# First full version of the DLRM tower: embedding gather and transposition, pairwise bilinear interaction, and the three-layer top network, with hand-placed semaphores on all five engines

A Trainium2 kernel in raw Bass, reviewed for correctness before it was run.

## The reference

~~~python
import numpy as np
import jax
import jax.numpy as jnp
def _softmax(x, axis=-1):
    return jax.nn.softmax(x, axis=axis)
def _gelu(x):
    return jax.nn.gelu(x, approximate=True)
def _silu(x):
    return jax.nn.silu(x)
def _sigmoid(x):
    return jax.nn.sigmoid(x)
def _layernorm(x, axis=-1, eps=1e-05):
    m = jnp.mean(x, axis=axis, keepdims=True)
    v = jnp.var(x, axis=axis, keepdims=True)
    return (x - m) / jnp.sqrt(v + eps)
def _scatter_add(tgt, idx, src, axis=0):
    return tgt.at[idx].add(src)
def _segment_sum(src, seg, n):
    return jax.ops.segment_sum(src, seg, n)
kernel_name = 'mk_dlrm_tower_d1_rec_r8_d90431'
def setup_inputs(seed: int=0):
    np.random.seed(seed)
    _w = jnp.asarray
    def _rec_inputs():
        import jax
        import jax.numpy as jnp
        _tk = jax.random.key(seed)
        dense_ctx = jax.random.normal(jax.random.fold_in(_tk, 190), (1024, 16), jnp.float32)
        ids = jnp.stack([jax.random.randint(jax.random.fold_in(_tk, 200 + f), (1024,), 0, v, jnp.int32) for f, v in enumerate([125000, 1000, 125000, 12500, 125000, 12500, 1250, 1000, 12500, 1000, 12500, 1000, 12500, 1250, 1250, 12500, 12500, 1000, 12500, 1250, 1250, 1000, 1250, 1250, 1250, 1250, 1000, 1000, 1000, 1000, 1000, 1000])], axis=1)
        tbl_0 = 0.05 * jax.random.normal(jax.random.fold_in(_tk, 500 + 0), (125000, 64), jnp.float32)
        tbl_1 = 0.05 * jax.random.normal(jax.random.fold_in(_tk, 500 + 1), (1000, 64), jnp.float32)
        tbl_2 = 0.05 * jax.random.normal(jax.random.fold_in(_tk, 500 + 2), (125000, 64), jnp.float32)
        tbl_3 = 0.05 * jax.random.normal(jax.random.fold_in(_tk, 500 + 3), (12500, 64), jnp.float32)
        tbl_4 = 0.05 * jax.random.normal(jax.random.fold_in(_tk, 500 + 4), (125000, 64), jnp.float32)
        tbl_5 = 0.05 * jax.random.normal(jax.random.fold_in(_tk, 500 + 5), (12500, 64), jnp.float32)
        tbl_6 = 0.05 * jax.random.normal(jax.random.fold_in(_tk, 500 + 6), (1250, 64), jnp.float32)
        tbl_7 = 0.05 * jax.random.normal(jax.random.fold_in(_tk, 500 + 7), (1000, 64), jnp.float32)
        tbl_8 = 0.05 * jax.random.normal(jax.random.fold_in(_tk, 500 + 8), (12500, 64), jnp.float32)
        tbl_9 = 0.05 * jax.random.normal(jax.random.fold_in(_tk, 500 + 9), (1000, 64), jnp.float32)
        tbl_10 = 0.05 * jax.random.normal(jax.random.fold_in(_tk, 500 + 10), (12500, 64), jnp.float32)
        tbl_11 = 0.05 * jax.random.normal(jax.random.fold_in(_tk, 500 + 11), (1000, 64), jnp.float32)
        tbl_12 = 0.05 * jax.random.normal(jax.random.fold_in(_tk, 500 + 12), (12500, 64), jnp.float32)
        tbl_13 = 0.05 * jax.random.normal(jax.random.fold_in(_tk, 500 + 13), (1250, 64), jnp.float32)
        tbl_14 = 0.05 * jax.random.normal(jax.random.fold_in(_tk, 500 + 14), (1250, 64), jnp.float32)
        tbl_15 = 0.05 * jax.random.normal(jax.random.fold_in(_tk, 500 + 15), (12500, 64), jnp.float32)
        tbl_16 = 0.05 * jax.random.normal(jax.random.fold_in(_tk, 500 + 16), (12500, 64), jnp.float32)
        tbl_17 = 0.05 * jax.random.normal(jax.random.fold_in(_tk, 500 + 17), (1000, 64), jnp.float32)
        tbl_18 = 0.05 * jax.random.normal(jax.random.fold_in(_tk, 500 + 18), (12500, 64), jnp.float32)
        tbl_19 = 0.05 * jax.random.normal(jax.random.fold_in(_tk, 500 + 19), (1250, 64), jnp.float32)
        tbl_20 = 0.05 * jax.random.normal(jax.random.fold_in(_tk, 500 + 20), (1250, 64), jnp.float32)
        tbl_21 = 0.05 * jax.random.normal(jax.random.fold_in(_tk, 500 + 21), (1000, 64), jnp.float32)
        tbl_22 = 0.05 * jax.random.normal(jax.random.fold_in(_tk, 500 + 22), (1250, 64), jnp.float32)
        tbl_23 = 0.05 * jax.random.normal(jax.random.fold_in(_tk, 500 + 23), (1250, 64), jnp.float32)
        tbl_24 = 0.05 * jax.random.normal(jax.random.fold_in(_tk, 500 + 24), (1250, 64), jnp.float32)
        tbl_25 = 0.05 * jax.random.normal(jax.random.fold_in(_tk, 500 + 25), (1250, 64), jnp.float32)
        tbl_26 = 0.05 * jax.random.normal(jax.random.fold_in(_tk, 500 + 26), (1000, 64), jnp.float32)
        tbl_27 = 0.05 * jax.random.normal(jax.random.fold_in(_tk, 500 + 27), (1000, 64), jnp.float32)
        tbl_28 = 0.05 * jax.random.normal(jax.random.fold_in(_tk, 500 + 28), (1000, 64), jnp.float32)
        tbl_29 = 0.05 * jax.random.normal(jax.random.fold_in(_tk, 500 + 29), (1000, 64), jnp.float32)
        tbl_30 = 0.05 * jax.random.normal(jax.random.fold_in(_tk, 500 + 30), (1000, 64), jnp.float32)
        tbl_31 = 0.05 * jax.random.normal(jax.random.fold_in(_tk, 500 + 31), (1000, 64), jnp.float32)
        _rk = jax.random.fold_in(_tk, 7)
        W_top1 = 0.0441942 * jax.random.normal(jax.random.fold_in(_tk, 801), (512, 512), jnp.float32)
        W_top2 = 0.0441942 * jax.random.normal(jax.random.fold_in(_tk, 802), (512, 256), jnp.float32)
        W_top3 = 0.0625 * jax.random.normal(jax.random.fold_in(_tk, 803), (256, 1), jnp.float32)
        b_top1 = jnp.zeros((512,), jnp.float32)
        b_top2 = jnp.zeros((256,), jnp.float32)
        return (dense_ctx, ids, tbl_0, tbl_1, tbl_2, tbl_3, tbl_4, tbl_5, tbl_6, tbl_7, tbl_8, tbl_9, tbl_10, tbl_11, tbl_12, tbl_13, tbl_14, tbl_15, tbl_16, tbl_17, tbl_18, tbl_19, tbl_20, tbl_21, tbl_22, tbl_23, tbl_24, tbl_25, tbl_26, tbl_27, tbl_28, tbl_29, tbl_30, tbl_31, W_top1, b_top1, W_top2, b_top2, W_top3)
    dense_ctx, ids, tbl_0, tbl_1, tbl_2, tbl_3, tbl_4, tbl_5, tbl_6, tbl_7, tbl_8, tbl_9, tbl_10, tbl_11, tbl_12, tbl_13, tbl_14, tbl_15, tbl_16, tbl_17, tbl_18, tbl_19, tbl_20, tbl_21, tbl_22, tbl_23, tbl_24, tbl_25, tbl_26, tbl_27, tbl_28, tbl_29, tbl_30, tbl_31, W_top1, b_top1, W_top2, b_top2, W_top3 = _rec_inputs()
    def _L0_rec_setup():
        import jax, jax.numpy as jnp
        import numpy as np
        key = jax.random.key(seed)
        k1, k2 = jax.random.split(key)
        B, F, D = (512, 32, 64)
        P = F * (F - 1) // 2
        x = jax.random.normal(k1, (B, F, D), dtype=jnp.float32)
        W = jax.random.normal(k2, (P, D, D), dtype=jnp.float32) * (1.0 / np.sqrt(D))
        return {'x': x, 'W': W}
    _L0_rec_all = _L0_rec_setup()
    _L0_rec_in = {k: v for k, v in _L0_rec_all.items() if k in ('W',)}
    del _L0_rec_all
    return {'dense_ctx': dense_ctx, 'ids': ids, 'tbl_0': tbl_0, 'tbl_1': tbl_1, 'tbl_2': tbl_2, 'tbl_3': tbl_3, 'tbl_4': tbl_4, 'tbl_5': tbl_5, 'tbl_6': tbl_6, 'tbl_7': tbl_7, 'tbl_8': tbl_8, 'tbl_9': tbl_9, 'tbl_10': tbl_10, 'tbl_11': tbl_11, 'tbl_12': tbl_12, 'tbl_13': tbl_13, 'tbl_14': tbl_14, 'tbl_15': tbl_15, 'tbl_16': tbl_16, 'tbl_17': tbl_17, 'tbl_18': tbl_18, 'tbl_19': tbl_19, 'tbl_20': tbl_20, 'tbl_21': tbl_21, 'tbl_22': tbl_22, 'tbl_23': tbl_23, 'tbl_24': tbl_24, 'tbl_25': tbl_25, 'tbl_26': tbl_26, 'tbl_27': tbl_27, 'tbl_28': tbl_28, 'tbl_29': tbl_29, 'tbl_30': tbl_30, 'tbl_31': tbl_31, 'W_top1': W_top1, 'b_top1': b_top1, 'W_top2': W_top2, 'b_top2': b_top2, 'W_top3': W_top3, 'L0_rec_W': _L0_rec_in['W']}
def reference(dense_ctx, ids, tbl_0, tbl_1, tbl_2, tbl_3, tbl_4, tbl_5, tbl_6, tbl_7, tbl_8, tbl_9, tbl_10, tbl_11, tbl_12, tbl_13, tbl_14, tbl_15, tbl_16, tbl_17, tbl_18, tbl_19, tbl_20, tbl_21, tbl_22, tbl_23, tbl_24, tbl_25, tbl_26, tbl_27, tbl_28, tbl_29, tbl_30, tbl_31, W_top1, b_top1, W_top2, b_top2, W_top3, L0_rec_W):
    import jax
    import jax.numpy as jnp
    def _L0_rec_ref(x, W):
        import jax, jax.numpy as jnp
        import numpy as np
        F = x.shape[1]
        idx_i, idx_j = np.triu_indices(F, k=1)
        xi = x[:, idx_i, :]
        xj = x[:, idx_j, :]
        left = jnp.einsum('bpd,pde->bpe', xi, W)
        out = jnp.sum(left * xj, axis=-1)
        return out
    e = jnp.stack([tbl_0[ids[:, 0]], tbl_1[ids[:, 1]], tbl_2[ids[:, 2]], tbl_3[ids[:, 3]], tbl_4[ids[:, 4]], tbl_5[ids[:, 5]], tbl_6[ids[:, 6]], tbl_7[ids[:, 7]], tbl_8[ids[:, 8]], tbl_9[ids[:, 9]], tbl_10[ids[:, 10]], tbl_11[ids[:, 11]], tbl_12[ids[:, 12]], tbl_13[ids[:, 13]], tbl_14[ids[:, 14]], tbl_15[ids[:, 15]], tbl_16[ids[:, 16]], tbl_17[ids[:, 17]], tbl_18[ids[:, 18]], tbl_19[ids[:, 19]], tbl_20[ids[:, 20]], tbl_21[ids[:, 21]], tbl_22[ids[:, 22]], tbl_23[ids[:, 23]], tbl_24[ids[:, 24]], tbl_25[ids[:, 25]], tbl_26[ids[:, 26]], tbl_27[ids[:, 27]], tbl_28[ids[:, 28]], tbl_29[ids[:, 29]], tbl_30[ids[:, 30]], tbl_31[ids[:, 31]]], axis=1)
    z = _L0_rec_ref(e, L0_rec_W)
    z = z.reshape(z.shape[0], -1)
    h = jnp.concatenate([z, dense_ctx], axis=1)
    h = jnp.maximum(h @ W_top1 + b_top1, 0.0)
    h = jnp.maximum(h @ W_top2 + b_top2, 0.0)
    y = h @ W_top3
    return y
_drawn_inputs = setup_inputs
def setup_inputs(seed=0):
    import zlib
    import numpy as np
    out = dict(_drawn_inputs(seed))
    spreads = {'b_top1': (0.0, 0.1), 'b_top2': (0.0, 0.1)}
    factors = {}
    for name, (base, spread) in spreads.items():
        noise = np.random.default_rng([zlib.crc32(name.encode()), seed]).standard_normal(out[name].shape)
        drawn = base * np.exp(spread * noise) if base else spread * noise
        out[name] = jnp.asarray(drawn.astype(out[name].dtype))
    for name, factor in factors.items():
        out[name] = (out[name] * factor).astype(out[name].dtype)
    return out
~~~

## The kernel

A first version; none has passed the check yet.

The kernel gathers 32 embedding fields for two halves of 512 rows, transposes two fields at a time into `xT`, and keeps all 496 bilinear weights resident in `Wsb`. Each step multiplies one field pair's weights on TensorE and forms the product with the partner fields on VectorE. A sliding 0/1 matrix `pick` then sums 64-partition halves into chosen rows of `zacc`. The resulting order of z is arbitrary, so `W_top1` is loaded with its rows permuted to match and zeros in unused rows. The top network runs on the transposed layout after each half, reusing the PSUM ring.

~~~python
import concourse.bass as bass
from concourse import mybir
from contextlib import ExitStack
FP32 = mybir.dt.float32
INT32 = mybir.dt.int32
ALU = mybir.AluOpType
ACT = mybir.ActivationFunctionType
BATCH, FIELDS, DIM, DENSE = 1024, 32, 64, 16
PAIRS = FIELDS * (FIELDS - 1) // 2
HID1, HID2 = 512, 256
PART = 128
HALF = 512
HALVES = BATCH // HALF
TILES = HALF // PART
LEVELS = FIELDS // 2
KT = 4
STEPS = [(m, mp) for m in reversed(range(LEVELS)) for mp in range(m, LEVELS)]
NS = len(STEPS)
COL = {step: PART * n for n, step in enumerate(STEPS)}
BLOCKS = []
for n, (m, mp) in enumerate(STEPS):
    BLOCKS += [(n, 0)] if mp == m else [(n, 0), (n, 1)]
GROUP = 4
GROUPS = len(BLOCKS) // GROUP
GROUPS_PER_KT = GROUPS // KT
LAG = 2
LRING, PRING, XRING = 3, 5, 4
LAST_BLOCK_OF_STEP = {s: b for b, (s, _) in enumerate(BLOCKS)}
def pair_row(i, j):
    return i * (2 * FIELDS - i - 1) // 2 + j - i - 1
def groups_after(s):
    done = s - LAG
    return [g for g in range(GROUPS) if BLOCKS[GROUP * g + GROUP - 1][0] == done]
def groups_left():
    return [g for g in range(GROUPS) if BLOCKS[GROUP * g + GROUP - 1][0] > NS - 1 - LAG]
def transposes_after(m, mp):
    return mp == max(m, LEVELS - 2)
def place(block):
    g = block // GROUP
    return g // GROUPS_PER_KT, 32 * (block % GROUP) + 2 * (g % GROUPS_PER_KT)
def top1_runs():
    runs = {}
    singles = []
    for b, (s, side) in enumerate(BLOCKS):
        m, mp = STEPS[s]
        kt, part = place(b)
        if m == mp:
            singles.append((kt, part + 1, pair_row(2 * m, 2 * m + 1), 0))
            continue
        runs.setdefault((2 * m + side, kt, b % GROUP), []).append((part, pair_row(2 * m + side, 2 * mp)))
    out = []
    for (_, kt, _), rows in runs.items():
        at = 0
        for n in range(1, len(rows) + 1):
            if n == len(rows) or rows[n][0] != rows[n - 1][0] + 2 or rows[n][1] != rows[n - 1][1] + 4:
                out.append((kt, *rows[at], n - at))
                at = n
    return out + singles
def build(nc, dense_ctx, ids, tables, W_top1, b_top1, W_top2, b_top2, W_top3, W, y):
    ctx = ExitStack()
    with ctx:
        def sb(name, shape, dt=FP32):
            return ctx.enter_context(nc.sbuf_tensor(name, shape, dt))
        def sem(name):
            return ctx.enter_context(nc.semaphore(name))
        ids_sb = sb("ids_sb", [PART, BATCH // PART, FIELDS], INT32)
        dense_sb = sb("dense_sb", [PART, BATCH // PART, DENSE])
        rows = sb("rows", [PART, XRING, TILES, 2 * DIM])
        xT = sb("xT", [PART, HALVES, LEVELS, HALF])
        Wsb = sb("Wsb", [PART, NS * PART])
        prod = sb("prod", [PART, PRING, 2, HALF])
        w1 = sb("w1", [PART, KT, HID1])
        w1d = sb("w1d", [DENSE, HID1])
        w2 = sb("w2", [PART, HID1 // PART, HID2])
        w3 = sb("w3", [PART, HID2 // PART])
        b1 = sb("b1", [PART, HID1 // PART])
        b2 = sb("b2", [PART, HID2 // PART])
        zT = sb("zT", [PART, KT, HALF])
        denseT = sb("denseT", [DENSE, HALVES, HALF])
        h1T = sb("h1T", [PART, HID1 // PART, HALF])
        h2T = sb("h2T", [PART, HID2 // PART, HALF])
        ysb = sb("ysb", [1, HALVES, HALF])
        ident = sb("ident", [PART, PART])
        pick = sb("pick", [PART, 62])
        left = ctx.enter_context(nc.psum_tensor("left", [PART, LRING, 2, HALF], FP32))
        zacc = ctx.enter_context(nc.psum_tensor("zacc", [PART, HALF], FP32))
        xps = ctx.enter_context(nc.psum_tensor("xps", [PART, HALF], FP32))
        ids_in = sem("ids_in")
        dense_in = sem("dense_in")
        consts_in = sem("consts_in")
        w1_in = sem("w1_in")
        w1_zeroed = sem("w1_zeroed")
        w_zeroed = sem("w_zeroed")
        w_in = [sem(f"w_in{m}") for m in range(LEVELS)]
        rows_in = [sem(f"rows_in{r}") for r in range(XRING)]
        ident_zeroed = sem("ident_zeroed")
        ident_made = sem("ident_made")
        pick_zeroed = sem("pick_zeroed")
        pick_made = sem("pick_made")
        x_transposed = sem("x_transposed")
        x_ready = sem("x_ready")
        dense_transposed = sem("dense_transposed")
        dense_ready = sem("dense_ready")
        left_ready = sem("left_ready")
        prod_ready = sem("prod_ready")
        groups_summed = sem("groups_summed")
        z_ready = sem("z_ready")
        h1_summed = sem("h1_summed")
        h1_ready = sem("h1_ready")
        h2_summed = sem("h2_summed")
        h2_ready = sem("h2_ready")
        y_summed = sem("y_summed")
        y_ready = sem("y_ready")
        y_out = sem("y_out")
        runs = top1_runs()
        block = ctx.enter_context(nc.Block())
        @block.sync
        def _(sp):
            sp.dma_start(ids_sb[:, :, :], ids.rearrange("(t p) f -> p t f", p=PART)).then_inc(ids_in, 16)
            sp.dma_start(dense_sb[:, :, :], dense_ctx.rearrange("(t p) k -> p t k", p=PART)).then_inc(dense_in, 16)
            for m in reversed(range(LEVELS)):
                col = COL[(m, m)]
                for side in range(2):
                    i = 2 * m + side
                    n = FIELDS - 1 - i
                    if n == 0:
                        continue
                    at = col + (DIM if side == 0 else PART)
                    sp.dma_start(
                        Wsb[DIM * side:DIM * side + DIM, at:at + n * DIM].rearrange("d (p e) -> d p e", e=DIM),
                        W[pair_row(i, i + 1):pair_row(i, i + 1) + n, :, :].rearrange("p d e -> d p e"),
                    ).then_inc(w_in[m], 16)
            sp.wait_ge(w1_zeroed, 1)
            for kt, part, row, n in runs:
                if n == 0:
                    dst, src = w1[part:part + 1, kt, :], W_top1[row:row + 1, :]
                    sp.dma_start(dst, src).then_inc(w1_in, 16)
                else:
                    for two in range(2):
                        src = W_top1[row + two:row + two + 4 * (n - 1) + 1:4, :]
                        dst = w1[part + two:part + two + 2 * (n - 1) + 1:2, kt, :]
                        sp.dma_start(dst, src).then_inc(w1_in, 16)
            sp.dma_start(w1d[:, :], W_top1[PAIRS:PAIRS + DENSE, :]).then_inc(consts_in, 16)
            sp.dma_start(w2[:, :, :], W_top2.rearrange("(k p) n -> p k n", p=PART)).then_inc(consts_in, 16)
            sp.dma_start(w3[:, :], W_top3.rearrange("(k p) n -> p (k n)", p=PART),
                         allow_slow_non_contiguous=True).then_inc(consts_in, 16)
            sp.dma_start(b1[:, :], b_top1.rearrange("(k p) -> p k", p=PART),
                         allow_slow_non_contiguous=True).then_inc(consts_in, 16)
            sp.dma_start(b2[:, :], b_top2.rearrange("(k p) -> p k", p=PART),
                         allow_slow_non_contiguous=True).then_inc(consts_in, 16)
            for h in range(HALVES):
                sp.wait_ge(y_ready, h + 1)
                sp.dma_start(y[HALF * h:HALF * h + HALF, :].rearrange("b n -> n b"), ysb[0:1, h, :]).then_inc(y_out, 16)
            sp.wait_ge(y_out, 16 * HALVES)
        @block.gpsimd
        def _(pool):
            nc.gpsimd.memset(ident[:, :], 0.0).then_inc(ident_zeroed, 1)
            pool.wait_ge(ident_zeroed, 1)
            nc.gpsimd.affine_select(out=ident[:, :], in_=ident[:, :], compare_op=ALU.not_equal, fill=1.0,
                                    base=0, pattern=[[-1, PART]], channel_multiplier=1).then_inc(ident_made, 1)
            pool.wait_ge(ids_in, 16)
            for h in range(HALVES):
                for m in reversed(range(LEVELS)):
                    n = LEVELS * h + LEVELS - 1 - m
                    if n >= XRING:
                        pool.wait_ge(x_transposed, n - XRING + 1)
                    for t in range(TILES):
                        for side in range(2):
                            f = 2 * m + side
                            nc.gpsimd.indirect_dma_start(
                                rows[:, n % XRING, t, DIM * side:DIM * side + DIM], None, tables[f][:, :],
                                bass.IndirectOffsetOnAxis(ap=ids_sb[:, TILES * h + t, f:f + 1], axis=0),
                            ).then_inc(rows_in[n % XRING], 16)
        @block.tensor
        def _(pe):
            def transpose_level(n):
                pe.wait_ge(rows_in[n % XRING], 16 * 2 * TILES * (n // XRING + 1))
                if n == 0:
                    pe.wait_ge(ident_made, 1)
                    pe.wait_ge(dense_ready, HALVES)
                else:
                    pe.wait_ge(x_ready, n)
                for t in range(TILES):
                    last = nc.tensor.transpose(xps[:, PART * t:PART * t + PART], rows[:, n % XRING, t, :], ident[:, :])
                last.then_inc(x_transposed, 1)
            def sum_group(h, g):
                part, k = g // GROUPS_PER_KT, g % GROUPS_PER_KT
                pe.wait_ge(prod_ready, NS * h + BLOCKS[GROUP * g + GROUP - 1][0] + 1)
                if k == 0 and KT * h + part > 0:
                    pe.wait_ge(z_ready, KT * h + part)
                for q in range(GROUP):
                    s, side = BLOCKS[GROUP * g + q]
                    last = nc.tensor.matmul(zacc[32 * q:32 * q + 32, :], pick[:, 30 - 2 * k:62 - 2 * k],
                                            prod[:, (NS * h + s) % PRING, side, :],
                                            start=(k == 0), stop=(k == GROUPS_PER_KT - 1), skip_group_check=True)
                last.then_inc(groups_summed, 1)
            pe.wait_ge(ident_made, 1)
            pe.wait_ge(dense_in, 16)
            for h in range(HALVES):
                if h:
                    pe.wait_ge(dense_ready, h)
                for t in range(TILES):
                    last = nc.tensor.transpose(xps[0:DENSE, PART * t:PART * t + PART],
                                               dense_sb[:, TILES * h + t, :], ident[:, :])
                last.then_inc(dense_transposed, 1)
            transpose_level(0)
            pe.wait_ge(w_zeroed, 1)
            pe.wait_ge(pick_made, 2)
            for h in range(HALVES):
                for s, (m, mp) in enumerate(STEPS):
                    at = NS * h + s
                    if mp == m:
                        pe.wait_ge(x_ready, LEVELS * h + LEVELS - m)
                        if h == 0:
                            pe.wait_ge(w_in[m], 16 if m == LEVELS - 1 else 32)
                    if at >= LRING:
                        pe.wait_ge(prod_ready, at - LRING + 1)
                    if h and s < LRING:
                        pe.wait_ge(h2_ready, 2 * h)
                        pe.wait_ge(y_ready, h)
                    col = COL[(m, mp)]
                    for side in range(1 if mp == m else 2):
                        half = slice(DIM * side, DIM * side + DIM)
                        last = nc.tensor.matmul(left[:, at % LRING, side, :], Wsb[half, col:col + PART],
                                                xT[half, h, m, :], start=True, stop=True)
                    last.then_inc(left_ready, 1)
                    if transposes_after(m, mp) and LEVELS * h + LEVELS - m < LEVELS * HALVES:
                        transpose_level(LEVELS * h + LEVELS - m)
                    for g in groups_after(s):
                        sum_group(h, g)
                for g in groups_left():
                    sum_group(h, g)
                pe.wait_ge(prod_ready, NS * (h + 1))
                pe.wait_ge(z_ready, KT * (h + 1))
                if h == 0:
                    pe.wait_ge(w1_in, 16 * sum(2 if n else 1 for *_, n in runs))
                    pe.wait_ge(consts_in, 16 * 5)
                for o in range(HID1 // PART):
                    cols = slice(PART * o, PART * o + PART)
                    for k in range(KT):
                        nc.tensor.matmul(left[:, o // 2, o % 2, :], w1[:, k, cols], zT[:, k, :],
                                         start=(k == 0), stop=False)
                    nc.tensor.matmul(left[:, o // 2, o % 2, :], w1d[:, cols], denseT[:, h, :],
                                     start=False, stop=True).then_inc(h1_summed, 1)
                for o in range(HID2 // PART):
                    for k in range(HID1 // PART):
                        if o == 0:
                            pe.wait_ge(h1_ready, HID1 // PART * h + k + 1)
                        last = nc.tensor.matmul(left[:, 2, o, :], w2[:, k, PART * o:PART * o + PART], h1T[:, k, :],
                                                start=(k == 0), stop=(k == HID1 // PART - 1))
                    last.then_inc(h2_summed, 1)
                for k in range(HID2 // PART):
                    pe.wait_ge(h2_ready, HID2 // PART * h + k + 1)
                    last = nc.tensor.matmul(left[0:1, 0, 0, :], w3[:, k:k + 1], h2T[:, k, :],
                                            start=(k == 0), stop=(k == HID2 // PART - 1))
                last.then_inc(y_summed, 1)
        @block.vector
        def _(dve):
            nc.vector.memset(pick[:, :], 0.0).then_inc(pick_zeroed, 1)
            for m in range(LEVELS):
                last = nc.vector.memset(Wsb[0:DIM, COL[(m, m)]:COL[(m, m)] + DIM], 0.0)
            last.then_inc(w_zeroed, 1)
            nc.vector.memset(w1[:, :, :], 0.0).then_inc(w1_zeroed, 1)
            dve.wait_ge(pick_zeroed, 1)
            nc.vector.memset(pick[0:DIM, 30:31], 1.0).then_inc(pick_made, 1)
            nc.vector.memset(pick[DIM:PART, 31:32], 1.0).then_inc(pick_made, 1)
            for h in range(HALVES):
                for s, (m, mp) in enumerate(STEPS):
                    at = NS * h + s
                    dve.wait_ge(left_ready, at + 1)
                    if at >= PRING:
                        old = at - PRING
                        g = LAST_BLOCK_OF_STEP[old % NS] // GROUP
                        dve.wait_ge(groups_summed, GROUPS * (old // NS) + g + 1)
                    sides = 1 if mp == m else 2
                    xj = xT[:, h, mp, :].unsqueeze(1).broadcast_to([PART, sides, HALF])
                    nc.vector.tensor_tensor(prod[:, at % PRING, 0:sides, :], left[:, at % LRING, 0:sides, :],
                                            xj, ALU.mult).then_inc(prod_ready, 1)
        @block.scalar
        def _(act):
            for h in range(HALVES):
                act.wait_ge(dense_transposed, h + 1)
                nc.scalar.copy(denseT[:, h, :], xps[0:DENSE, :]).then_inc(dense_ready, 1)
            def copy_level(n):
                act.wait_ge(x_transposed, n + 1)
                nc.scalar.copy(xT[:, n // LEVELS, LEVELS - 1 - n % LEVELS, :], xps[:, :]).then_inc(x_ready, 1)
            def copy_part(h, g):
                if g % GROUPS_PER_KT == GROUPS_PER_KT - 1:
                    part = g // GROUPS_PER_KT
                    act.wait_ge(groups_summed, GROUPS * h + g + 1)
                    if h:
                        act.wait_ge(h1_summed, HID1 // PART * h)
                    nc.scalar.copy(zT[:, part, :], zacc[:, :]).then_inc(z_ready, 1)
            copy_level(0)
            for h in range(HALVES):
                for s, (m, mp) in enumerate(STEPS):
                    if transposes_after(m, mp) and LEVELS * h + LEVELS - m < LEVELS * HALVES:
                        copy_level(LEVELS * h + LEVELS - m)
                    for g in groups_after(s):
                        copy_part(h, g)
                for g in groups_left():
                    copy_part(h, g)
                act.wait_ge(consts_in, 16 * 5)
                for o in range(HID1 // PART):
                    act.wait_ge(h1_summed, HID1 // PART * h + o + 1)
                    if h:
                        act.wait_ge(h2_summed, HID2 // PART * h)
                    nc.scalar.activation(h1T[:, o, :], left[:, o // 2, o % 2, :], ACT.Relu,
                                         bias=b1[:, o:o + 1]).then_inc(h1_ready, 1)
                for o in range(HID2 // PART):
                    act.wait_ge(h2_summed, HID2 // PART * h + o + 1)
                    if h:
                        act.wait_ge(y_summed, h)
                    nc.scalar.activation(h2T[:, o, :], left[:, 2, o, :], ACT.Relu,
                                         bias=b2[:, o:o + 1]).then_inc(h2_ready, 1)
                act.wait_ge(y_summed, h + 1)
                nc.scalar.copy(ysb[0:1, h, :], left[0:1, 0, 0, :]).then_inc(y_ready, 1)
TABLES = [f"tbl_{f}" for f in range(FIELDS)]
INPUTS = ["dense_ctx", "ids", *TABLES, "W_top1", "b_top1", "W_top2", "b_top2", "W_top3", "L0_rec_W"]
def kernel(**inputs):
    import numpy as np
    import concourse.bacc as bacc
    from concourse.bass_utils import run_bass_kernel_spmd
    nc = bacc.Bacc("TRN2", target_bir_lowering=False, num_devices=1)
    arrays, aps = {}, {}
    for name in INPUTS:
        a = np.ascontiguousarray(inputs[name])
        arrays[f"in_{name}"] = a
        aps[name] = nc.dram_tensor(f"in_{name}", a.shape, mybir.dt.from_np(a.dtype), kind="ExternalInput").ap()
    y = nc.dram_tensor("out_y", (BATCH, 1), FP32, kind="ExternalOutput").ap()
    build(nc, aps["dense_ctx"], aps["ids"], [aps[t] for t in TABLES], aps["W_top1"], aps["b_top1"],
          aps["W_top2"], aps["b_top2"], aps["W_top3"], aps["L0_rec_W"], y)
    r = run_bass_kernel_spmd(nc, [arrays], core_ids=[0])
    return r.results[0]["out_y"]
~~~

## The check

The check is the build for the chip, then a run in the instruction-level simulator with its race detector on. The run must end, and the outputs must be finite and agree with the reference within bounds. The ways it can end:

A. it passes
B. a data race: two accesses to the same memory (SBUF, PSUM or DRAM) that nothing orders, a PSUM bank conflict among them
C. a semaphore race: a wait that different increments can meet, or an increment or clear that is not ordered with a wait and can change what the wait sees
D. deadlock or hang: instructions wait on each other for ever, whether the build finds the cycle, the simulator stops, or the run times out
E. NaN or inf turns up in an output or on the way
F. wrong values: finite, but they differ from the reference by more than the check allows
G. a read of memory that was never written or still holds another tile's data, or an access out of bounds
H. the build refuses the kernel: no space, an operand or instruction that the hardware rules do not allow, or a check of the builder such as low-precision accumulation
I. the chip stops the program with an error

## The review, before the run

**Sizes.** There are 136 steps and 256 blocks (16 diagonal, 240 off-diagonal). That makes 64 groups, 16 per `zacc` pass.
- SBUF: xT 65536, Wsb 69632, prod 20480 and the rest total about 209.2 kB per partition. About 213.0 kB (208 KiB) is usable, so it fits narrowly.
- PSUM: `left` takes 6 banks, `zacc` 1 and `xps` 1, exactly 8.

**`left` ring (3 slots).** PE waits `prod_ready >= at - LRING + 1`, so VectorE has finished step at-3. The top network starts after `prod_ready >= NS*(h+1)`. The first three steps of half 1 wait `h2_ready >= 2` and `y_ready >= 1`, which cover every ScalarE read of the slots. Row tiles 0 and 64 write different banks (`side`). Safe.

**`prod` ring (5 slots), the likeliest deadlock.** VectorE at step X waits for the group holding the last block of X-5. That group can close up to two steps later, at X-3, because at most three further blocks follow. PE sums it at its own step X-1 (`LAG = 2`), before it needs anything from step X. Inside that sum PE needs from VectorE only step X-3 finished. `groups_left()` covers steps 134 and 135, and step 135 needs only old step 130. No cycle.

**`zacc`.** The first group of each pass waits `z_ready >= KT*h + part`. ScalarE copies after `groups_summed` reaches the pass's last group. Both engines walk the same order: level transpose or copy, then groups. Each `q` writes its own 32-partition quadrant. The Trainium skill's PSUM page says a start flag clears one bank over only the quadrants written, so the four interleaved accumulations do not disturb each other.

**`xps` and `rows`.** A transpose waits `x_ready >= n`; dense uses wait `dense_ready`. Each row slot receives 8 gathers × 16 = 128 per use. PE waits 128·(n//4+1), and Pool refills only after `x_transposed >= n-3`. No partial count is ever waited on. Level 16 is transposed after step (0,14) of half 0, and ScalarE matches it.

**Other semaphores.**
- `w_in[m]` gets 32 (16 at m = 15), `consts_in` 80 and `pick_made` 2; each is waited at its full total.
- `w1_in` is counted from the same `runs` list that issues the DMAs.
- `zT`, `h1T` and `h2T` reuse in half 1 is guarded by `h1_summed`, `h2_summed` and `y_summed`.
- `last.then_inc(w_zeroed, 1)` leans on in-order completion within VectorE.

**Uninitialised reads.** A diagonal step reads only `Wsb[0:64, col:col+128]`: 64 zeroed columns and 64 loaded ones. The unwritten lower half is never used. `w1` is zeroed before its loads (`w1_zeroed`), and `zacc` is written on all 128 partitions.

**Indices.** Weight columns for one m are consecutive: side 0 starts at col+64 with 31-2m matrices and ends on the level boundary. `pick[:, 30-2k:62-2k]` puts the ones in columns 2k and 2k+1, matching `place`. For a fixed field and `q`, mp advances by two, so part moves by 2 and the `W_top1` row by 4, as `top1_runs` requires. Diagonal blocks use part+1 only. Dense rows 496–511 follow z. Layouts of `w2`, `w3`, `b1` and `b2` agree with their use.

**Numerics.** Everything is fp32 with short sums and no cancellation.

**Least trust.** The builder's acceptance of some forms is the weakest point:
- column-tiled output at partition 96 in `zacc[32 * q:32 * q + 32, :]` without an explicit tile position;
- the step-2 partition slices of `w1` as DMA destinations;
- the merge `"(k p) n -> p (k n)"`, which is legal only because n is 1.

The Trainium skill's TensorE page allows start partitions 0/32/64/96. The one-row partition-step rule on its SBUF page is stated for compute engines, not DMA. The interleaved `w1` loads touch disjoint partitions, so only a detector using bounding ranges would object.

Chances: A 0.60, B 0.08, C 0.02, D 0.03, E 0.01, F 0.05, G 0.02, H 0.18, I 0.01.

Forecast: A.

## The result

The version passed the check.

## Why

One run is shown, a pass, with nothing left out. It shows that the whole holds together. The slips below are worked from the code and were not run.

**`prod` ring.** Before VectorE overwrites a slot at step X, it waits for the group holding the last block of step X-5. In the worst case that group closes at step X-3; step 0's group, for example, also holds steps 1 and 2. PE sums it at step X-1, because `done = s - LAG` with `LAG = 2`. The increment of `left_ready` for step X comes after that sum in PE's order, so VectorE finds the group already summed. With `LAG = 6`, PE would sum step 0's group at step 8. It would first wait there for `prod_ready` of 6, while VectorE at step 5 waits for that group. That is a deadlock.

**`xT`.** VectorE reads `xT[:, h, mp, :]` but never waits on `x_ready`. The order runs through PE: ScalarE's copy raises `x_ready`, PE waits `x_ready` at `LEVELS * h + LEVELS - m`, and its matmul raises `left_ready`. PE does this under `if mp == m:`. That suffices because `for mp in range(m, LEVELS)` puts the diagonal step first, and every later partner is an earlier level. If the inner order were reversed, PE's matmul in the first step of a level could read that level's `xT` slice before the copy.

**`left` banks.** Three slots of two banks, plus `zacc` and `xps`, fill all eight. `pe.wait_ge(prod_ready, at - LRING + 1)` returns a slot to PE. `pe.wait_ge(prod_ready, NS * (h + 1))` comes before the top network reuses the slots. In the second half, `h2_ready` and `y_ready` guard the first three steps. These two wait on ScalarE because it, not VectorE, was the last reader. The two 64-row matmuls of an off-diagonal step write different banks through `side`.

**`zacc`.** Four sums are open in one bank, each with its own `start=(k == 0)`. A start clears the written-bits of the bank only in the quadrants written, and `32 * q` gives each sum its own quadrant. Two such sums in one quadrant would lose partial results. A pass begins only after `z_ready` reports that the previous one was copied out.

**Padding.** There are 512 rows of z for 496 pairs. Each of the 16 diagonal blocks leaves one row whose product is zero, because the first 64 weight columns are zeroed, and the matching `w1` row is zeroed too. Without either memset, a matmul would read memory that was never written. `sp.wait_ge(w1_zeroed, 1)` orders the zeroing of `w1` before its loads.

**Shared DMA semaphores.** Each `rows_in` slot gets eight gathers, 128 per use, and is waited on at the full total. Pool refills only after `x_transposed`, so no later gather can fill an earlier count. `w_in[m]`, `w1_in` and `consts_in` are also waited on at full totals.

**Space.** The tensors total 209,176 bytes per partition, against about 212,992. A sixth `prod` slot of 4,096 bytes would exceed that figure.

The pass also settles that the builder takes the partition-96 outputs, the stepped `w1` destinations and the merged `W_top3` view. It does not tell which waits are essential and which are implied by others. No margin of the numeric comparison is shown.

## On a chip

The simulator pass does not show that the chip places the `w1` loads the same way, since their destinations step two partitions at a time. The Trainium skill's page "DMA: Bandwidth & Descriptors" says that a DMA takes its partitions from dim 0, where this step sits, but it reports no measurement of a step of two. The code also lets one increment, `last.then_inc(w_zeroed, 1)`, stand for sixteen memsets, and nothing shown tests that on a chip.

## The review in hindsight

The forecast of A was right. The step that did most to rule out a deadlock was the ring count: "PE sums it at its own step X-1 (`LAG = 2`), before it needs anything from step X." It used the worst-case closing step of a group instead of assuming that groups and steps coincide. The places given least trust were all questions of builder acceptance, and the pass closed them.

There is a real gap. `xT` is never treated as a buffer of its own. VectorE reads it with no wait on `x_ready`, and safety depends on the chain through PE and on the diagonal step coming first. The code does hold this, but the review did not close it.

The line "Everything is fp32 with short sums and no cancellation" also claims too much. The embeddings and weights are drawn from normal distributions, so their products have mixed signs and do cancel. The usable ground was that the arithmetic is fp32 throughout.

## What to carry to other kernels

When a ring slot is freed by a grouped consumer, find the latest step at which a group can close. Add the consumer's lag, and check that by then it needs nothing from the waiting step or a later one. For a reader with no wait of its own on a buffer's writer, write down the chain through the other engine and the loop order on which it depends. When several sums are open in one PSUM bank, check that each starting matmul writes its own quadrant.
